# A change to a kernel

A Trainium2 kernel in raw Bass. Each change is traced through the code before it is run; then its result is given, and at the end why.

## The inputs

From the reference program:

~~~python
kernel_name = 'mk_gps_d2_gnn_r32_6c3144'
~~~

The reference program's inputs, by name, type and shape:

~~~text
x: float32 [3125, 256]
src: int32 [50000]
dst: int32 [50000]
edge_weight: float32 [50000]
L0_gnn_Ws: float32 [4, 256, 64]
L0_gnn_bs: float32 [4, 64]
L0_gnn_aw: float32 [4, 129]
L0_gnn_ab: float32 [4]
L0_mix_W_qkv: float32 [256, 768]
L0_mix_b_qkv: float32 [768]
L0_mix_W_out: float32 [256, 256]
L0_mix_b_out: float32 [256]
L0_ffn_gate_w: float32 [256, 16]
L0_ffn_gate_b: float32 [16]
L0_ffn_w1: float32 [16, 256, 512]
L0_ffn_b1: float32 [16, 512]
L0_ffn_w2: float32 [16, 512, 256]
L0_ffn_b2: float32 [16, 256]
L0_ffn_gamma: float32 [256]
L0_ffn_beta: float32 [256]
L1_gnn_W: float32 [256, 256]
L1_gnn_att_src: float32 [4, 64]
L1_gnn_att_dst: float32 [4, 64]
L1_gnn_bias: float32 [256]
L1_mix_w_norm1: float32 [256]
L1_mix_w_qkv: float32 [256, 768]
L1_mix_w_out: float32 [256, 256]
L1_mix_b_out: float32 [256]
L1_mix_w_norm2: float32 [256]
L1_ffn_Wr: float32 [256, 8]
L1_ffn_br: float32 [8]
L1_ffn_W1: float32 [8, 256, 512]
L1_ffn_b1: float32 [8, 512]
L1_ffn_W2: float32 [8, 512, 256]
L1_ffn_b2: float32 [8, 256]
L1_ffn_gamma: float32 [256]
L1_ffn_beta: float32 [256]
~~~

## The kernel

This version passes the check below. Parts that the changes do not touch are left out, as marked.

~~~python
from contextlib import ExitStack
import concourse.bass as bass
from concourse import mybir
F32 = mybir.dt.float32
I32 = mybir.dt.int32
U32 = mybir.dt.uint32
BF16 = mybir.dt.bfloat16
ALU = mybir.AluOpType
ACT = mybir.ActivationFunctionType
AX = mybir.AxisListType.X
P = 128
NN = 3125
NP = 125
TN = 25
D = 256
DC = D // P
H = 4
HD = D // H
# ... lines 19 to 30 left out
G1_BINS = -(-NN // B1)
G1_N = (NE + G1_BINS * (P - 1)) // P
G1_N += -G1_N % 8
W1 = HD + 1
ROW1 = H * W1 + H
TB = 5
NB = TN // TB
# ... lines 38 to 62 left out
class Order:
    def __init__(self, eng, sem):
        self.eng, self.sem, self.n, self.off = eng, sem, 0, None
# ... lines 66 to 71 left out
    def settle(self):
        self.eng.wait_ge(self.sem, self.value())
    def settle_alone(self):
        wait_alone(self.eng, self.sem, self.value())
# ... lines 76 to 80 left out
def wait_alone(eng, sem, value):
    eng.wait_ge(sem, value)
    if not isinstance(value, int):
        eng.nop(nofuse=True)
# ... lines 85 to 114 left out
def group_bins(o, bin_of, column, reached, ps_column, ps_row, iota_groups, nbins, ngroups, s_col, s_row, done):
    o.eng.sem_inc(s_col, 1)
# ... lines 117 to 123 left out
def turn_starts(nc, pe, start, ps_column, ps_row, reached, ident, one, nbins, ngroups, s_col, s_row, done):
    pe.wait_ge(s_col, 2 * done + 1)
    n = start.shape[0]
    nc.tensor.transpose(ps_column[0:nbins, 0:n], start[:, 0:nbins], ident[0:n, 0:n]).then_inc(s_row, 1)
    pe.wait_ge(s_col, 2 * done + 2)
    nc.tensor.matmul(ps_row[0:1, 0:ngroups], one[0:nbins, 0:1], reached[0:nbins, 0:ngroups], start=True, stop=True).then_inc(s_row, 1)
# ... lines 130 to 165 left out
def keep_transposed(act, sem, xT, ps):
    flat = xT.rearrange("p t c n -> p (t c n)")
    act.activation(flat[:, 0:4 * DC * NP].rearrange("p (b n) -> p b n", b=2), ps[:, 0:2, 0:2 * DC * NP], ACT.Copy)
    act.activation(flat[:, 4 * DC * NP:], ps[:, 2, 0:DC * NP], ACT.Copy).then_inc(sem, 1)
# ... lines 170 to 175 left out
        for at, sem, value in stops:
# ... lines 177 to 202 left out
def scatters_landed(pool, s_scat, count):
    for half in range(2):
        pool.wait_ge(s_scat[half], 16 * sum(t // RUN % 2 == half for t in range(count)))
class Memory:
# ... lines 207 to 214 left out
    def ps(self, name, shape, dt=F32):
        bank = self.ctx.enter_context(self.nc.psum_tensor(f"{self.stage}_{name}", [P, 512], dt))
        size = 1
        for n in shape[1:]:
            size *= n
        flat = bank[0:shape[0], 0:size]
        return flat if len(shape) == 2 else flat.rearrange("p (a b) -> p a b", a=shape[1])
    def banks(self, name, n, dt=F32):
        return self.ctx.enter_context(self.nc.psum_tensor(f"{self.stage}_{name}", [P, n, 512], dt))
    def sem(self, name):
        self.sems.append(self.nc.alloc_semaphore(f"{self.stage}_{name}"))
        return self.sems[-1]
def stage_project0(nc, a, k):
    with ExitStack() as ctx:
# ... lines 229 to 272 left out
        wout = m.sb("wout", [P, DC, D])
        bout = m.sb("bout", [NP, D])
# ... lines 275 to 347 left out
        s_mix = m.sem("mixed")
# ... lines 349 to 353 left out
        def _(sp):
# ... lines 355 to 371 left out
            sp.dma_start(bout[:], a["L0_mix_b_out"].partition_broadcast(NP)).then_inc(s_w, 16)
# ... lines 373 to 381 left out
            sp.sem_inc(s_tab, 16)
# ... lines 383 to 389 left out
        def _(pool):
# ... lines 391 to 398 left out
            nc.gpsimd.memset(k["ident"][:], 0.0).then_inc(s_const, 1)
            nc.gpsimd.memset(k["before"][:], 1.0).then_inc(s_const, 1)
            nc.gpsimd.memset(k["one"][:], 1.0).then_inc(s_const, 1)
# ... lines 402 to 417 left out
        def _(act):
# ... lines 419 to 421 left out
            def keep_xT(t):
                wait_alone(act, s_xT, t + 1)
                nc.scalar.activation(xT[:], ps_T[:, 0:DC, 0:NP], ACT.Copy).then_inc(s_xTs, 1)
            def step(t, last):
# ... lines 426 to 429 left out
                for j in range(2):
                    nc.scalar.activation(qkc[:, j, :], qk[:, j, :], ACT.Copy, accum_out=sums[:, j:j + 1]).then_inc(s_sum, 1)
# ... lines 432 to 436 left out
                act.sem_inc(s_sq, 1)
# ... lines 438 to 444 left out
            act.sem_inc(s_sq, 1)
# ... lines 446 to 450 left out
            nc.scalar.activation(kvT[:].rearrange("p a d -> p (a d)"), ps_T[:].rearrange("p a d -> p (a d)"), ACT.Copy).then_inc(s_kvTs, 1)
            act.wait_ge(s_kw, 1)
            nc.scalar.activation(kw[:], ps_mix[:], ACT.Copy).then_inc(s_kws, 1)
            def keep_qvT(t):
                act.wait_ge(s_qvT, t + 1)
                act.wait_ge(s_mix, max(t, 1))
                nc.scalar.activation(qvT[:, t % 2], turned[t % 2][:, :, 0:NP], ACT.Copy).then_inc(s_qvTs, 1)
# ... lines 458 to 460 left out
        def _(dve):
# ... lines 462 to 488 left out
            dve.sem_inc(s_cnt, 1)
# ... lines 490 to 545 left out
            dve.sem_inc(s_var, 1)
            for b in range(0, TN * R1, RB):
                rank_count_bins(o, bin_of1[:], cnt, mask, k["iota"], b, RB)
                dve.sem_inc(s_tally, 1)
            o.settle()
            dve.sem_inc(s_cnt, 1)
# ... lines 552 to 638 left out
            dve.sem_inc(s_mixd, 1)
            def mix(t, b):
                xt = row_of(k["x"], t)
                wait_alone(dve, s_mix, t + 2)
# ... lines 643 to 650 left out
        def _(pe):
            mm = nc.tensor.matmul
# ... lines 653 to 655 left out
            mm(ps_rank[:, 1, 0:G0_BINS], k["one"][:], cnt[:, 0:G0_BINS], start=True, stop=True).then_inc(s_base, 1)
# ... lines 657 to 664 left out
                    last = nc.tensor.transpose(ps_T[:, c, 0:NP], xn[:, c * P:(c + 1) * P], k["ident"][0:NP, 0:NP])
# ... lines 666 to 684 left out
            pe.sem_inc(s_kv, 1)
            pe.wait_ge(s_cnt, 2)
            mm(ps_rank[:, 0, :], k["before"][:], cnt[:], start=True, stop=True)
            mm(ps_rank[:, 1, :], k["one"][:], cnt[:], start=True, stop=True).then_inc(s_base, 1)
# ... lines 689 to 705 left out
                    last = nc.tensor.transpose(pT[:, b, c * P:(c + 1) * P], kv[:, c, b * P:(b + 1) * P], k["ident"][:])
# ... lines 707 to 713 left out
            pe.sem_inc(s_mix, 1)
# ... lines 715 to 719 left out
                        last = nc.tensor.transpose(turned[t % 2][:, j * DC + c, 0:NP], rows[:, t, c * P:(c + 1) * P], k["ident"][0:NP, 0:NP])
                last.then_inc(s_qvT, 1)
            def mix(t):
# ... lines 723 to 728 left out
                last.then_inc(s_mix, 1)
# ... lines 730 to 736 left out
def stage_edges0(nc, a, k):
    with ExitStack() as ctx:
# ... lines 739 to 787 left out
        s_sc = m.sem("scores")
# ... lines 789 to 807 left out
        def _(sp):
# ... lines 809 to 817 left out
        def _(pool):
# ... lines 819 to 838 left out
        def _(dve):
# ... lines 840 to 845 left out
            def scores(s, q, i):
# ... lines 847 to 853 left out
                nc.vector.tensor_tensor(sc, sc, rows[:, q * 2:q * 2 + 2, D:], ALU.add).then_inc(s_sc, 1)
# ... lines 855 to 880 left out
            v.tensor_copy(identb[:], k["ident"][:]).then_inc(s_pick, 1)
# ... lines 882 to 907 left out
            dve.sem_inc(s_srck, 1)
            peeled = o.n
            def step(s, q, i):
# ... lines 911 to 917 left out
                if not over:
# ... lines 919 to 921 left out
                    if first and s == AHEAD:
# ... lines 923 to 926 left out
                        dve.sem_inc(s_digits, 1)
# ... lines 928 to 935 left out
        def _(act):
            def evacuate(s, q):
                act.wait_ge(s_T, s + 1)
                nc.scalar.activation(hotT[:, q % 2], ps_T[q % 2][0:NP, :, 0:P], ACT.Copy).then_inc(s_Tk, 1)
            def keep(s, q):
                block_of = act.value_load(k["bin0"][0:1, bass.ds(s, 1)], min_val=0, max_val=G0_BINS - 1)
# ... lines 942 to 945 left out
            def step(s, q, i):
                if i is not None:
                    act.wait_ge(s_sc, s + 1)
# ... lines 949 to 962 left out
            nc.scalar.activation(turned[:], ps_A[0:G0_BINS, 1, 0:H * NP].rearrange("p (h n) -> p h n", h=H), ACT.Copy).then_inc(s_turnk, 1)
            act.wait_ge(s_const, 2 + H)
            act.sem_inc(s_keep, RING)
# ... lines 966 to 969 left out
        def _(pe):
            def transpose(s, q):
                pe.wait_ge(s_hot, s + 1)
                for j in range(2):
                    halves = hot[:, q * 2 + j, :].bitcast(BF16).rearrange("p (n b) -> p n b", b=2)
                    last = nc.tensor.transpose(ps_T[q % 2][0:NP, j, 0:P], halves[:, :, 1], identb[:])
                last.then_inc(s_T, 1)
# ... lines 977 to 1010 left out
            nc.tensor.matmul(ps_A[:, 0, 0:GROUPS], k["one"][0:1, :], bins[:], start=True, stop=True).then_inc(s_bin, 1)
# ... lines 1012 to 1026 left out
def stage_gate(nc, a, k):
    with ExitStack() as ctx:
# ... lines 1029 to 1052 left out
        earlier = m.sb("earlier", [NP, E0])
# ... lines 1054 to 1082 left out
        def _(sp):
# ... lines 1084 to 1087 left out
        def _(act):
# ... lines 1089 to 1097 left out
            nc.scalar.activation(k["b1T"][:], ps_b[:, 0:E0 * F0 // P], ACT.Copy).then_inc(s_bk, 1)
# ... lines 1099 to 1108 left out
        def _(dve):
# ... lines 1110 to 1118 left out
            def measure(u):
# ... lines 1120 to 1124 left out
                dve.sem_inc(s_var, 1)
# ... lines 1126 to 1131 left out
            def keep_logits(u):
# ... lines 1133 to 1137 left out
                dve.sem_inc(s_Lk, 1)
# ... lines 1139 to 1183 left out
            dve.sem_inc(s_cnt, 1)
            o.done(v.tensor_tensor_scan(earlier[:], k["one"][0:NP, 0:E0], cnt[:], 0.0, ALU.mult, ALU.add))
# ... lines 1186 to 1210 left out
        def _(pe):
            pe.wait_ge(s_w, 16 * 3)
            nc.tensor.transpose(ps_b[:, 0:E0 * F0 // P], b1r[:], k["ident"][0:E0 * F0 // P, 0:E0 * F0 // P]).then_inc(s_b, 1)
# ... lines 1214 to 1219 left out
                        last = nc.tensor.transpose(place[:, c, :], rows[:, u * TB + j, c * P:(c + 1) * P], k["ident"][0:NP, 0:NP])
# ... lines 1221 to 1237 left out
            nc.tensor.matmul(ps_rank[0:NP, 0, :], k["before"][0:NP, 0:NP], cnt[:], start=True, stop=True)
            nc.tensor.matmul(ps_rank[0:NP, 1, :], k["one"][0:NP, 0:NP], cnt[:], start=True, stop=True).then_inc(s_base, 1)
            turn_starts(nc, pe, start, ps_T[:, 0], ps_T[:, 1], reached, k["ident"], k["one"], E0, X_N + 2, s_col, s_row, 0)
def stage_experts(nc, a, k):
    with ExitStack() as ctx:
# ... lines 1243 to 1282 left out
        s_h = m.sem("hidden_made")
# ... lines 1284 to 1288 left out
        def turns(eng, step, count=X_N):
# ... lines 1290 to 1303 left out
        def _(pool):
# ... lines 1305 to 1316 left out
        def _(sp):
# ... lines 1318 to 1353 left out
        def _(act):
            def keep_x(s, q):
                act.wait_ge(s_xT, s + 1)
                nc.scalar.activation(xT[:, q % 2], ps_x[q % 2][:], ACT.Copy).then_inc(s_xTk, 1)
            def copy_w1(s):
                e = expert(act, s)
                if after(s, 1):
                    wait_alone(act, s_h, s)
                else:
                    act.wait_ge(s_col, PLANE)
                nc.scalar.activation(w1[:].rearrange("p c f -> p (c f)"), k["w1"][:, bass.ds(e, 1), :, :].rearrange("p a c f -> p (a c f)"),
                                     ACT.Copy).then_inc(s_w1, 1)
# ... lines 1366 to 1382 left out
        def _(dve):
# ... lines 1384 to 1389 left out
            dve.sem_inc(s_digits, 1)
# ... lines 1391 to 1408 left out
            def keep_h(s, q):
                e = expert(dve, s)
                wait_alone(dve, s_h, s + 1)
# ... lines 1412 to 1429 left out
        def _(pe):
# ... lines 1431 to 1433 left out
                    last = nc.tensor.transpose(ps_x[q % 2][:, c, :], xs[:, q, c * P:(c + 1) * P], k["ident"][:])
                last.then_inc(s_xT, 1)
            def first_product(s, q):
# ... lines 1437 to 1442 left out
                last.then_inc(s_h, 1)
# ... lines 1444 to 1471 left out
def stage_project1(nc, a, k):
    with ExitStack() as ctx:
# ... lines 1474 to 1477 left out
        w, qT, kvz, rms, x, rows = k["w_p1"], k["qT"], k["kvz"], k["rms"], k["x"], k["normed"]
# ... lines 1479 to 1481 left out
        att = m.sb("att", [P, 2, D])
# ... lines 1483 to 1497 left out
        lin = m.sb("lin", [NP, TB, H * W1])
# ... lines 1499 to 1510 left out
        ps_T = m.banks("ps_T", 3)
        ps_p = m.banks("ps_p", 2)
        ps_v = m.banks("ps_v", 2)
        ps_kv = m.ps("ps_kv", [P, DC * (P + 1)])
# ... lines 1515 to 1527 left out
        s_q = m.sem("q_made")
# ... lines 1529 to 1542 left out
        s_sc = m.sem("score_rows")
# ... lines 1544 to 1552 left out
        def _(sp):
            for j, name in enumerate(("L1_gnn_att_src", "L1_gnn_att_dst")):
                sp.dma_start(att[:, j, :], a[name].rearrange("h o -> (h o)").partition_broadcast(P)).then_inc(s_w, 16)
# ... lines 1556 to 1565 left out
            extra = B1 * G1_BINS - NN
            sp.dma_start(k["table1"][NN:B1 * G1_BINS, :], zrow[0:extra, :]).then_inc(s_zero, 16)
            sp.dma_start(k["score1"][NN:, :], zrow[0:extra, 0:2 * H]).then_inc(s_zero, 16)
            sp.dma_start(k["table1"][B1 * G1_BINS:, :], zrow[:]).then_inc(s_zero, 16)
            to = k["table1"][0:NN, :].rearrange("(p t) d -> p t d", p=NP)
            for t in range(TN):
                sp.wait_ge(s_vxk, t + 1)
                sp.dma_start(to[:, t, 0:H * W1], lin[:, t % TB, :]).then_inc(s_tab, 16)
            sp.wait_ge(s_sc, 1)
            for rows_ in (slice(0, EVEN), slice(EVEN, NP)):
                sp.dma_start(to[rows_, :, H * W1:], score[rows_, :, 0:H]).then_inc(s_zero, 16)
# ... lines 1577 to 1583 left out
        def _(pool):
# ... lines 1585 to 1605 left out
        def _(act):
# ... lines 1607 to 1612 left out
            def normalise(u):
                act.wait_ge(s_back, u + 1)
                for j, t in enumerate(columns(u)):
                    last = nc.scalar.activation(rows[:, t, :], x[:, t, :], ACT.Identity, scale=unroots[:, u, 1, j:j + 1], bias=back[:, t:t + 1])
                last.then_inc(s_xn, 1)
            def keep_tile(t, j):
                act.wait_ge(s_vx, t + 1)
                nc.scalar.activation(lin[:, j, :].rearrange("p (h c) -> p h c", h=H)[:, :, 0:HD],
                                     ps_v[0:NP, t % 2, 0:D].rearrange("p (h c) -> p h c", h=H), ACT.Copy, scale=rms[:, t:t + 1])
                nc.scalar.activation(score[:, t, :], ps_v[0:NP, t % 2, D:D + 2 * H], ACT.Copy, scale=rms[:, t:t + 1]).then_inc(s_vxk, 1)
                act.wait_ge(s_low, t + 1)
                nc.scalar.activation(low[:, j, :], low[:, j, :], ACT.Exp)
                nc.scalar.activation(val[:, j, :, 0:P], ps_p[0:NP, t % 2, D:].rearrange("p (c n) -> p c n", c=DC), ACT.Copy).then_inc(s_exp, 1)
            def project(u):
# ... lines 1627 to 1633 left out
                for j, t in enumerate(columns(u)):
# ... lines 1635 to 1644 left out
            for c in range(DC):
                last = nc.scalar.activation(w[:, c, 0:3 * D], w[:, c, 0:3 * D], ACT.Copy, scale=n1[:, c:c + 1])
# ... lines 1647 to 1653 left out
        def _(dve):
# ... lines 1655 to 1714 left out
            def project(u):
# ... lines 1716 to 1721 left out
                dve.wait_ge(s_q, n)
# ... lines 1723 to 1760 left out
            def clear(n):
                size = G1_BINS * (W1 + 1) // 3
# ... lines 1763 to 1767 left out
            for c in range(DC):
                for j in range(2):
                    o.settle()
                    o.done(v.tensor_tensor(wprod[:], w[:, c, 3 * D:4 * D], att[:, j, :], ALU.mult))
# ... lines 1772 to 1774 left out
            dve.sem_inc(s_wa, 1)
# ... lines 1776 to 1805 left out
            dve.sem_inc(s_sc, 1)
# ... lines 1807 to 1809 left out
            for c in range(DC):
                o.done(v.tensor_tensor(kvz[:, c, 0:P], kvs_of[c][:, 0:P], same[:], ALU.mult))
                o.done(v.tensor_scalar(kvz[:, c, P:], heads, kvs_of[c][:, P:], None, ALU.mult))
# ... lines 1813 to 1820 left out
        def _(pe):
            mm = nc.tensor.matmul
# ... lines 1823 to 1825 left out
            mm(ps_kv, zrow[:, 0:P], w[:, 0, 0:DC * (P + 1)], start=True, stop=False, skip_group_check=True)
            def state(t):
                pe.wait_ge(s_k, t + 1)
                for c in range(DC):
                    last = mm(kvs_of[c], key[:, t % TB, c * P:(c + 1) * P], val[:, t % TB, c, :], start=False, stop=False, skip_group_check=True)
                last.then_inc(s_kv, 1)
            def turn(u):
# ... lines 1833 to 1835 left out
                for j, place in enumerate(tile_places(ps_T)):
                    for c in range(DC):
                        last = nc.tensor.transpose(place[:, c, :], rows[:, u * TB + j, c * P:(c + 1) * P], k["ident"][0:NP, 0:NP])
                last.then_inc(s_xT, 1)
            def queries(u):
                pe.wait_ge(s_xTk, u + 1)
                for part, t0, n, bank, at in PIECES:
                    for c in range(DC):
                        last = mm(ps_T[:, bank, at:at + n * NP].rearrange("p (t n) -> p t n", t=n), w[:, c, part * P:(part + 1) * P],
                                  xT[:, t0:t0 + n, c, :], start=c == 0, stop=c == DC - 1)
                last.then_inc(s_q, 1)
            for u in range(NB):
# ... lines 1848 to 1851 left out
                for j, t in enumerate(columns(u)):
                    if t >= 2:
                        pe.wait_ge(s_k, t - 1)
                    for c in range(DC):
                        last = mm(ps_p[0:NP, t % 2, :], xT[:, j, c, :], w[:, c, D:3 * D], start=c == 0, stop=c == DC - 1)
# ... lines 1857 to 1859 left out
                    for c in range(DC):
                        last = mm(ps_v[0:NP, t % 2, 0:D + 2 * H], xT[:, j, c, :], w[:, c, 3 * D:], start=c == 0, stop=c == DC - 1)
# ... lines 1862 to 1865 left out
            mm(ps_kv, zrow[:, 0:P], w[:, 0, 0:DC * (P + 1)], start=False, stop=True, skip_group_check=True).then_inc(s_kv, 1)
            pe.wait_ge(s_l, 1)
            nc.tensor.transpose(ps_T[0:H, 0, 0:NP], least[:], k["ident"][0:NP, 0:NP]).then_inc(s_lT, 1)
            pe.wait_ge(s_l, 2)
            mm(ps_T[:, 1, 0:H], leastb[:], k["ident"][0:H, 0:H], start=True, stop=True).then_inc(s_lT, 1)
def stage_edges1(nc, a, k):
    with ExitStack() as ctx:
        m = Memory(nc, ctx, "e1")
        TG = 8
# ... lines 1875 to 1878 left out
        SPLIT = 3
        HALF = TG // 2
        PARTS = [slice(0, G1_BINS // 2), slice(G1_BINS // 2, G1_BINS)]
        MIXED = (TN - 1) // 2
        wout, bout, n2, normed, kvz = k["wout_p1"], k["bout_p1"], k["n2"], k["normed"], k["kvz"]
        spare = k["record1"].rearrange("p e f -> p (e f)")
        att = spare[0:NP, 0:D]
        attT = spare[:, D:D + DC * NP].rearrange("p (c n) -> p c n", c=DC)
# ... lines 1887 to 1893 left out
        nodes = m.sb("nodes", [P, G1_BINS, 2 * H])
        to = m.sb("to", [P, G1_BINS])
        own = m.sb("own", [P, G1_BINS])
        ownrow = k["q_room"][:, 0:G1_BINS * W1].rearrange("p (k w) -> p k w", k=G1_BINS)
        acc = k["sums1"].rearrange("p (b w) -> p b w", b=G1_BINS)
        at = G1_BINS * (W1 + 1)
        state = k["room"][:, at:at + RING * TG * (W1 + 1)].rearrange("p (j q w) -> p j q w", j=RING, q=TG)
        at += RING * TG * (W1 + 1)
# ... lines 1902 to 1905 left out
        turned = m.sb("turned", [G1_BINS, 2, P])
        left = m.sb("left", [P, G1_N])
        pick = left[0:G1_BINS]
# ... lines 1909 to 1920 left out
        scale = m.sb("scale", [P, RING, TG])
        tos3 = m.sb("tos3", [P, SPLIT, G1_N], BF16)
        z3 = m.sb("z3", [P, SPLIT, TG], BF16)
        spreads = m.sb("spreads", [P, TG, 2, SPLIT, H], BF16)
        found = m.sb("found", [P, 2 * TG, H])
        score = m.sb("score", [P, TG, H])
        ex = m.sb("ex", [P, TG, H])
        zend = m.sb("zend", [P, 2, G1_BINS])
# ... lines 1929 to 1938 stand in the diff
        s_const = m.sem("const_ready")
        s_binT = m.sem("block_scores_turned")
        s_binTk = m.sem("block_scores_turned_kept")
        s_bin = m.sem("blocks_spread")
        s_pick = m.sem("picks_ready")
        s_tos = m.sem("tile_scores")
        s_rows = [m.sem(f"rows{j}") for j in range(RING)]
        s_hot = m.sem("one_hot")
        s_hot4 = m.sem("one_hot_over_heads")
        s_hT = m.sem("one_hot_T")
        s_hTk = m.sem("one_hot_T_kept")
# ... lines 1950 to 1953 left out
        s_sc = m.sem("scores")
        s_ex = m.sem("exponentials")
        s_wt = m.sem("weights")
        s_scale = m.sem("scales")
        s_agg = m.sem("added_up")
        s_acc = m.sem("accumulated")
        s_keep = m.sem("sums_kept")
        s_end = m.sem("own_differences")
        s_oe = m.sem("own_exponentials")
# ... lines 1963 to 1969 stand in the diff
        s_att = m.sem("mix_rows")
        s_attT = m.sem("mix_rows_turned")
        s_attTk = m.sem("mix_rows_turned_kept")
        s_mix = m.sem("mix_outputs")
        s_h = m.sem("mix_added")
        s_x = m.sem("x_added")
        s_sq = m.sem("mix_squares")
        s_var = m.sem("mix_variance")
# ... lines 1978 to 1995 left out
        def known(i):
            return isinstance(i, int)
        def mixing(i, j, u, odd, even):
            if not known(i):
                (odd if j % 2 == 0 else even)(u * 2 + j // 2)
            elif i % 2:
                odd((i - 1) // 2)
            else:
                even((i - 2) // 2)
        def a_tile(t):
            return not known(t) or 0 <= t < TN
        def row_of(t3, t):
            return t3[:, bass.ds(t, 1), :].rearrange("p a d -> p (a d)")
        def sums_of(j):
            return ps_A2[:, j % 2 * 2:j % 2 * 2 + 2]
# ... lines 2011 to 2013 left out
        def _(sp):
            by_lane = k["score1"].rearrange("(n k) c -> n (k c)", n=B1)
            rows_of = k["table1"][0:B1 * G1_BINS, :].rearrange("(n k) d -> n k d", n=B1)
# ... lines 2017 to 2019 left out
            sp.wait_ge(s_num, TN)
            for h in range(H):
                sp.dma_start(ownrow[h * B1:(h + 1) * B1], rows_of[:, :, h * W1:(h + 1) * W1]).then_inc(s_own, 16)
            for n, part in enumerate(PARTS):
# ... lines 2024 to 2028 left out
        def _(pool):
# ... lines 2030 to 2045 left out
        def _(dve):
# ... lines 2047 to 2055 left out
            def mark(i, j, u):
                dve.wait_ge(s_rows[j], 128 * (u + 1 + (j == RING - 1)))
                dve.wait_ge(s_hot, i + 1)
                v.tensor_tensor(by_head(marked[:]), over_heads(j), spread(rows[:, j, :, H * W1:].unsqueeze(3), P, TG, H, B1),
                                ALU.mult).then_inc(s_mk, 1)
            def scores(i, j):
                sc = score[:]
                wait_alone(dve, s_S, i + 1)
                o.done(v.tensor_reduce(found[:], ps_S.rearrange("p x (c h) -> p x h c", c=SPLIT), AX, ALU.add))
                to_and_top = found[:].rearrange("p (t a) h -> p t a h", a=2)
                o.settle()
                o.done(v.tensor_tensor(sc, rows[:, j, :, H * W1:], to_and_top[:, :, 0], ALU.add))
# ... lines 2068 to 2070 left out
                v.tensor_tensor(sc, sc, to_and_top[:, :, 1], ALU.subtract).then_inc(s_sc, 1)
            def ready_to_add(i, j):
                wait_alone(dve, s_scale, i + 1)
                if not (known(i) and i < RING):
                    wait_alone(dve, s_keep, (i - RING + 1) * TG)
                v.tensor_copy(state[:, j, :, W1], tiles_of(tops, i, 1))
                wait_alone(dve, s_agg, i + 1)
            def add_tile(i, j, q):
                before = state[:, j, q - 1, 0:W1] if q else state[:, (j - 1) % RING, TG - 1, 0:W1]
                if not (known(i) and i == 0 and q == 0):
                    dve.wait_ge(s_acc, i * TG + q)
                v.scalar_tensor_tensor(state[:, j, q, 0:W1], before, scale[:, j, q:q + 1], sums_of(j)[:, q // HALF, q % HALF * W1:(q % HALF + 1) * W1],
# ... lines 2083 to 2087 left out
            def in_head_column(out, parts):
                shape = [P, TG, SPLIT, H]
                return v.tensor_tensor(out, spread(parts.rearrange("p c t -> p t c").unsqueeze(3), *shape),
                                       spread(headsel[:].unsqueeze(1).unsqueeze(1), *shape), ALU.mult)
            def raise_tops(i, add):
                to_i = tiles_of(tos, i)
                o.done(in_head_column(spreads[:, :, 0], tos3[:, :, bass.ds(i * TG, TG)]))
                wait_alone(dve, s_mT, i + 1)
                o.done(v.tensor_reduce(most[:].rearrange("p (b t) -> p b t", b=2),
                                       ps_mT[:].rearrange("p b (t e) -> p b t e", t=HALF), AX, ALU.max))
                add(0)
# ... lines 2099 to 2106 stand in the diff
                o.done(v.tensor_tensor(z[:, 0, :], tiles_of(tops, i), to_i, ALU.add))
                o.done(v.tensor_tensor(z[:, 1, :], tiles_of(tops, i, 1), to_i, ALU.add))
                add(3)
                o.settle()
                o.done(v.scalar_tensor_tensor(z[:], z[:], 0.2, z[:], ALU.mult, ALU.max))
                add(4)
                o.settle()
                o.done(v.tensor_copy(z3[:, 0], z[:, 1, :]))
# ... lines 2115 to 2120 left out
                o.settle_alone()
# ... lines 2122 to 2127 left out
                o.settle_alone()
                dve.sem_inc(s_spr, 1)
# ... lines 2130 to 2141 left out
            o.done(v.tensor_copy(bins[:], k["bin1"][:]))
# ... lines 2143 to 2145 left out
            v.tensor_copy(identb[:], k["ident"][:]).then_inc(s_const, 1)
# ... lines 2147 to 2152 left out
            v.tensor_copy(acc[:, :, W1], own[:]).then_inc(s_const, 1)
            dve.wait_ge(s_bin, 1)
            spread_bins = ps_mT[:, 0, 0:G1_N]
            v.tensor_scalar(pick[:], spread_bins[0:G1_BINS], k["number"][0:G1_BINS, :], None, ALU.is_equal).then_inc(s_pick, 1)
# ... lines 2157 to 2162 left out
            o.done(v.tensor_copy(tos[:], ps_A2[:, 0, 0:G1_N]))
            o.done(v.tensor_copy(owns[:], ps_A2[:, 1, 0:G1_N]))
# ... lines 2165 to 2174 left out
            def divide(t):
                wait_alone(dve, s_num, t + 1)
                v.tensor_scalar(z8[:], ps_num[:, :, P:], 1e-6, None, ALU.add).then_inc(s_den, 1)
# ... lines 2178 to 2181 left out
                v.tensor_tensor(att.rearrange("p (c h n) -> p c h n", c=DC, h=4), ps_num[:, :, 0:P].rearrange("p c (h n) -> p c h n", h=4),
                                spread(z8[:].unsqueeze(3), *parts), ALU.mult).then_inc(s_att, 1)
            def add_mix(t):
                wait_alone(dve, s_mix, t + 1)
                v.scalar_tensor_tensor(row_of(normed, t), row_of(normed, t), rms[:, bass.ds(t, 1)], ps_out, ALU.mult, ALU.add).then_inc(s_h, 1)
                wait_alone(dve, s_h, t + 1)
                v.tensor_tensor(row_of(k["x"], t), row_of(k["x"], t), row_of(normed, t), ALU.add).then_inc(s_x, 1)
            def add_gbias(u):
                if u == 0:
                    dve.wait_ge(s_x, TN)
# ... lines 2192 to 2202 stand in the diff
                adds = not (known(i) and i < 2)
                def add(q):
                    if adds:
                        add_tile(i - 2, two_before, q)
                if not over:
                    mark(i, j, u)
                if not (known(i) and (i < 1 or i > TURNS)):
                    scores(i - 1, before)
                if not over:
                    one_hot(i + 1, (j + 1) % RING)
                if not (known(i) and (i < 1 or i > TURNS)):
# ... lines 2214 to 2216 left out
                if not over:
                    raise_tops(i, add)
                    mixing(i, j, u, odd, even)
                    if known(i) and GBIAS_FROM <= i < GBIAS_FROM + NB:
# ... lines 2221 to 2230 left out
            o.done(v.tensor_tensor(zend[:, 1, :], acc[:, :, W1], to[:], ALU.add))
# ... lines 2232 to 2237 left out
            for part in PARTS:
                own_part, sums = ownrow[:, part, :], acc[:, part, 0:W1]
                w = acc[:, part, HD:W1]
                n = part.stop - part.start
                o.done(v.tensor_tensor(own_part, own_part, spread(own[:, part].unsqueeze(2), P, n, W1), ALU.mult))
# ... lines 2243 to 2254 left out
            dve.wait_ge(s_x, TN)
            for t in range(TN):
                o.done(v.scalar_tensor_tensor(normed[:, t, :], normed[:, t, :], rs[:, t:t + 1], n2, ALU.mult, ALU.mult))
            o.settle()
            o.done(v.tensor_tensor(k["x"][:], k["x"][:], normed, ALU.add))
        @block.scalar
        def _(act):
            def keep_hot(i, j):
# ... lines 2263 to 2271 stand in the diff
                                         ACT.Copy).then_inc(s_keep, 1)
            def over_heads(i, q):
                wait_alone(act, s_hot, i + 1)
                nc.scalar.activation(hot4[:, q % 2].rearrange("p t (h n) -> p t h n", h=H), spread(hot[:, q].unsqueeze(2), P, TG, H, B1),
                                     ACT.Copy).then_inc(s_hot4, 1)
            def stage_q(t):
                if not (known(t) and t == 0):
# ... lines 2279 to 2299 stand in the diff
                if u is not None:
                    over_heads(i + 1, (j + 1) % RING)
                if not (known(i) and i < 3):
                    keep_sums(i - 3, (j - 3) % RING)
                if u is not None:
                    mixing(i, j, u, odd, even)
                    keep_hot(i + 1, (j + 1) % RING)
# ... lines 2307 to 2309 left out
            nc.scalar.activation(turned[:], ps_mT[0:G1_BINS, 1, 0:2 * P].rearrange("p (a b) -> p a b", a=2), ACT.Copy).then_inc(s_binTk, 1)
# ... lines 2311 to 2319 left out
        def _(pe):
            mm = nc.tensor.matmul
            def turn_hot(i, j):
                wait_alone(pe, s_hot4, i + 1)
                if not (known(i) and i == 0):
                    wait_alone(pe, s_hTk, i)
# ... lines 2326 to 2328 left out
            def turn_marked(i):
                wait_alone(pe, s_mk, i + 1)
                for q in range(TG):
                    last = nc.tensor.transpose(ps_mT[:, q // HALF, q % HALF * P:(q % HALF + 1) * P], marked[:, q, :], k["ident"][:])
                last.then_inc(s_mT, 1)
            def add_up(i, j):
                wait_alone(pe, s_wt, i + 1)
                for q in range(TG):
                    at = q % HALF * W1
                    for h in range(H):
                        last = mm(sums_of(j)[h * B1:(h + 1) * B1, q // HALF, at:at + W1], weight[:, q, h * B1:(h + 1) * B1],
                                  rows[:, j, q, h * W1:(h + 1) * W1], start=True, stop=True)
                last.then_inc(s_agg, 1)
            def spread_to_edges(i, j):
                wait_alone(pe, s_spr, i + 1)
                wait_alone(pe, s_hTk, i + 1)
                for q in range(TG):
                    last = mm(ps_S[:, 2 * q:2 * q + 2, :].rearrange("p a x -> p (a x)"), hotT[:, j % 2, q, :], spreads[:, q].rearrange("p a c h -> p (a c h)"),
                              start=True, stop=True)
# ... lines 2348 to 2385 stand in the diff
            for n, t in enumerate((to, own)):
                last = nc.tensor.transpose(ps_mT[0:G1_BINS, 1, n * P:(n + 1) * P], t[:], k["ident"][:])
            last.then_inc(s_binT, 1)
            pe.wait_ge(s_binTk, 1)
            pe.wait_ge(s_pick, 1)
            for n in range(2):
                last = mm(ps_A2[:, n, 0:G1_N], turned[:, n, :], pick[:], start=True, stop=True)
            last.then_inc(s_tos, 1)
            turn_hot(0, RING - 1)
            turns(pe, step, range(1))
def stage_ffn1(nc, a, k, out):
    with ExitStack() as ctx:
# ... lines 2398 to 2412 left out
        added = m.sb("added", [NP, D])
# ... lines 2414 to 2447 left out
        ps_T = m.banks("ps_T", 3)
        ps_h2 = m.banks("ps_h", 2)
        ps_h = [ps_h2[:, 0, 0:3 * NP], ps_h2[:, 1, 0:3 * NP], ps_T[:, 0, 0:3 * NP], ps_T[:, 1, 0:3 * NP]]
        ps_y = [m.ps(f"ps_y{i}", [P, D]) for i in range(2)]
        ps_r = m.banks("ps_r", 1)[:, 0, :]
        ps_total, ps_logit, ps_share = ps_r[:, 0:DC], ps_r[0:1, 16:16 + E1], ps_r[:, 32:32 + TOPK]
        ps_b1, ps_of, ps_b2 = ps_y[1][:, 0:E1 * FC], ps_r[0:E1, 128:128 + NP], ps_r[0:NP, 256:256 + D]
        s_att = [m.sem(f"attended{u}") for u in range(NB)]
# ... lines 2456 to 2482 left out
        s_h = m.sem("hidden_made")
# ... lines 2484 to 2499 left out
        def _(sp):
            attended = k["attended1"][0:NN, :].rearrange("(p t) d -> p t d", p=NP)
            for u in range(NB):
                for half in HALVES:
                    sp.dma_start(rows[half, group(u), :], attended[half, group(u), :]).then_inc(s_att[u], 16)
# ... lines 2505 to 2515 left out
            for n, (begin, end) in enumerate(ENDS):
# ... lines 2517 to 2521 left out
        def _(pool):
            for u in range(NB):
                pool.wait_ge(s_xn, u + 1)
                for t in columns(u):
# ... lines 2526 to 2529 left out
                    nc.gpsimd.tensor_tensor(added[:], rows[:, 0, :] if t == 1 else added[:], rows[:, t, :], ALU.add).then_inc(s_add, 1)
        @block.scalar
        def _(act):
# ... lines 2533 to 2550 left out
            for n, row in enumerate((route[:], route[:], share[:, 1:2])):
# ... lines 2552 to 2555 left out
            e = [act.value_load(expert[0:1, r:r + 1], min_val=0, max_val=E1 - 1) for r in range(TOPK)]
            nc.scalar.activation(w1[:, 1].rearrange("p c f -> p (c f)"), of_w1[:, bass.ds(e[1], 1), :].rearrange("p a n -> p (a n)"),
                                 ACT.Copy).then_inc(s_c1b, 1)
            act.wait_ge(s_b1k, 1)
            for r in range(TOPK):
                nc.scalar.activation(b1[:, r, :], b1_all[:, bass.ds(e[r], 1), :].rearrange("p a c -> p (a c)"), ACT.Copy).then_inc(s_b1c, 1)
# ... lines 2562 to 2568 left out
            def hidden(u):
                if u >= 2:
                    act.wait_ge(s_y, (u - 1) * TB)
                for f in range(FF):
                    for b, (j, n) in enumerate(HB):
                        i = u * PER + f * len(HB) + b
                        act.wait_ge(s_h, i + 1)
# ... lines 2576 to 2588 left out
        def _(dve):
# ... lines 2590 to 2602 left out
            def add(u):
                dve.wait_ge(s_att[u], 32)
# ... lines 2605 to 2669 left out
            e = [dve.value_load(expert[0:1, r:r + 1], min_val=0, max_val=E1 - 1) for r in range(TOPK)]
# ... lines 2671 to 2683 left out
            dve.sem_inc(s_tot, 1)
# ... lines 2685 to 2708 left out
            for n, (begin, end) in enumerate(ENDS):
# ... lines 2710 to 2725 left out
        def _(pe):
            mm = nc.tensor.matmul
            one = k["one"]
            def turn(u):
                if u:
                    pe.wait_ge(s_xTk, u)
                for j, place in enumerate(tile_places(ps_T)):
                    for c in range(DC):
                        last = nc.tensor.transpose(place[:, c, :], rows[:, u * TB + j, c * P:(c + 1) * P], k["ident"][0:NP, 0:NP])
                last.then_inc(s_xT, 1)
            pe.wait_ge(s_w, 16 * 4)
            nc.tensor.transpose(ps_b1, b1_rows[:], k["ident"][0:E1 * FC, 0:E1 * FC]).then_inc(s_b1, 1)
# ... lines 2738 to 2741 left out
            for c in range(DC):
                last = mm(ps_total[:, c:c + 1], added[:, c * P:(c + 1) * P], one[0:NP, 0:1], start=True, stop=True)
            last.then_inc(s_sum, 1)
            pe.wait_ge(s_tot, 1)
            for c in range(DC):
                last = mm(ps_logit, total[:, c:c + 1], wr[:, c, :], start=c == 0, stop=c == DC - 1)
# ... lines 2748 to 2750 left out
            def first_product(u):
                for f in range(FF):
                    for b, (j, n) in enumerate(HB):
# ... lines 2754 to 2760 left out
                        for c in range(DC):
                            last = mm(ps_h[i % 4][:, 0:n * NP].rearrange("p (t n) -> p t n", t=n), w1[:, f // FC, c, f % FC * P:(f % FC + 1) * P],
                                      xT[:, u * TB + j:u * TB + j + n, c, :], start=c == 0, stop=c == DC - 1)
                        last.then_inc(s_h, 1)
            def second_product(u):
                pe.wait_ge(s_hk, (u + 1) * PER)
                for j, t in enumerate(columns(u)):
                    if t >= 2:
                        pe.wait_ge(s_yk, t - 1)
                    for f in range(FF):
                        last = mm(ps_y[t % 2][0:NP, :], hT[u % 2][:, f, j, :], w2[:, f // FC, f % FC, :], start=f == 0, stop=f == FF - 1)
# ... lines 2772 to 2775 left out
            mm(ps_share, one[0:1, :], share[:], start=True, stop=True)
            mm(ps_of, share_of[:], one[0:1, 0:NP], start=True, stop=True).then_inc(s_sh, 1)
            pe.wait_ge(s_shk, 1)
            mm(ps_b2, weight_of[:], b2_all[:], start=True, stop=True).then_inc(s_b2, 1)
# ... lines 2780 to 2785 left out
def build(nc, a, out):
    with ExitStack() as ctx:
# ... lines 2788 to 2792 left out
        k = {
# ... lines 2794 to 2797 left out
            "ident": keep("ident", [P, P]),
            "before": keep("before", [P, P]),
            "one": keep("one", [P, P]),
# ... lines 2801 to 2805 left out
            "bin1": keep("bin1", [1, G1_N], I32),
# ... lines 2807 to 2816 left out
            "table1": dram("table1", [B1 * G1_BINS + P, ROW1]),
            "plane1": dram("plane1", [P, G1_N]),
            "score1": dram("score1", [B1 * G1_BINS, 2 * H]),
            "attended1": dram("attended1", [B1 * G1_BINS, D]),
# ... lines 2821 to 2823 left out
        with ExitStack() as late:
# ... lines 2825 to 2835 left out
            for name, shape in (("wout_p1", [P, DC, D]), ("bout_p1", [NP, D]), ("n2", [NP, D]), ("gbias", [NP, D]), ("kvz", [P, DC, P + 4]),
                                ("q_room", [P, G1_BINS * W1]), ("room", [P, TOPK * TN * D]), ("rec", [P, G1_N + 8, 2]), ("plane", [P, 2, G1_N])):
# ... lines 2838 to 2840 left out
            with nc.sbuf_tensor("w_p1", [P, DC, 4 * D + 2 * H], F32) as w_p1:
# ... lines 2842 to 2866 left out
~~~

## The check

Each version is built for the chip and then run in the instruction-level simulator with its race detector on. The run must end, and the outputs must be finite and agree with the reference within bounds. A version can fail by a data race, a semaphore race, a deadlock, NaN or inf, wrong values, a read of memory that it has not written, or a refusal by the build. The simulator fills memory that was never written with NaN and refuses most reads of bytes that still belong to an earlier tile.

## Change 1, to the kernel above

~~~diff
--- before.py
+++ after.py
@@ -1929,10 +1929,12 @@
         ps_hT1 = m.banks("ps_hT", 1)
         ps_hT = ps_hT1[:, 0, :].bitcast(BF16).rearrange("p (t e) -> p t e", t=TG)
         ps_mT = m.banks("ps_mT", 2)
-        ps_S = m.ps("ps_S", [P, 2 * TG, SPLIT * H])
+        ps_S1 = m.banks("ps_S", 1)
+        SPREADS = 2 * TG * SPLIT * H
+        ps_S = ps_S1[:, 0, 0:SPREADS].rearrange("p (x a) -> p x a", x=2 * TG)
         ps_A2 = m.banks("ps_A", 4)
-        ps_num = ps_mT[0:NP, 0, 0:DC * (P + 4)].rearrange("p (c n) -> p c n", c=DC)
-        ps_out = ps_mT[0:NP, 1, 0:D]
+        ps_num = ps_S1[0:NP, 0, SPREADS:SPREADS + DC * (P + 4)].rearrange("p (c n) -> p c n", c=DC)
+        ps_out = ps_S1[0:NP, 0, SPREADS:SPREADS + D]
         ps_attT = ps_hT1[:, 0, 0:DC * NP].rearrange("p (c n) -> p c n", c=DC)
         s_in = m.sem("nodes_in")
         s_own = m.sem("own_rows")
@@ -1963,7 +1965,6 @@
         s_done = m.sem("averaged")
         s_out = m.sem("written")
         s_q = m.sem("q_staged")
-        s_top = m.sem("marked_scores_read")
         s_num = m.sem("mix_numerators")
         s_den = m.sem("mix_denominators")
         s_rz = m.sem("mix_reciprocals")
@@ -2099,8 +2100,7 @@
                 o.settle()
                 o.done(v.tensor_tensor(most[:], most[:], tiles_of(owns, i), ALU.max))
                 add(1)
-                o.settle_alone()
-                dve.sem_inc(s_top, 1)
+                o.settle()
                 o.done(v.tensor_tensor_scan(tiles_of(tops, i, 1), tiles_of(same, i), most[:], column(tops, i * TG), ALU.mult, ALU.max))
                 add(2)
                 o.settle()
@@ -2192,11 +2192,11 @@
                 xs = k["x"][:, u * TB:(u + 1) * TB, :]
                 o.done(v.tensor_tensor(xs, xs, spread(gbias.unsqueeze(1), NP, TB, D), ALU.add))
             def odd(t):
+                if a_tile(t - 2):
+                    add_mix(t - 2)
+            def even(t):
                 if a_tile(t):
                     divide(t)
-            def even(t):
-                if a_tile(t):
-                    add_mix(t)
             def step(i, j, u):
                 over = u is None
                 before, two_before = (j - 1) % RING, (j - 2) % RING
@@ -2263,9 +2263,11 @@
                 act.wait_ge(s_hT, i + 1)
                 nc.scalar.activation(hotT[:, j % 2], ps_hT[:], ACT.Copy).then_inc(s_hTk, 1)
             def keep_sums(i, j):
+                _, blocks = nc.values_load_multi_w_load_instructions(
+                    k["bin1"][0:1, bass.ds(i * TG, TG)], engines=[mybir.EngineType.Activation], min_val=0, max_val=G1_BINS - 1,
+                    skip_runtime_bounds_check_because="each is a count of blocks begun, less one")
                 wait_alone(act, s_acc, i * TG + TG)
-                for q in range(TG):
-                    block_of = act.value_load(k["bin1"][0:1, bass.ds(i * TG + q, 1)], min_val=0, max_val=G1_BINS - 1)
+                for q, block_of in enumerate(blocks):
                     if not (known(i) and i == 0 and q == 0):
                         wait_alone(act, s_keep, i * TG + q)
                     nc.scalar.activation(acc[:, bass.ds(block_of, 1), :].rearrange("p a w -> p (a w)"), state[:, j, q, :],
@@ -2279,21 +2281,25 @@
                     wait_alone(act, s_num, t)
                 nc.scalar.activation(q, k["qT"][:, bass.ds(t, 1), :, :].rearrange("p a c n -> p (a c) n"), ACT.Copy).then_inc(s_q, 1)
             def keep_attT(t):
-                if a_tile(t):
-                    wait_alone(act, s_attT, t + 1)
-                    nc.scalar.activation(attT, ps_attT, ACT.Copy).then_inc(s_attTk, 1)
+                wait_alone(act, s_attT, t + 1)
+                nc.scalar.activation(attT, ps_attT, ACT.Copy).then_inc(s_attTk, 1)
             def add_squares(t):
                 wait_alone(act, s_h, t + 1)
                 nc.scalar.activation(square, row_of(normed, t), ACT.Square, accum_out=k["ms"][:, bass.ds(t, 1)]).then_inc(s_sq, 1)
+            def turned_mix(t):
+                if a_tile(t):
+                    keep_attT(t)
             def odd(t):
-                if a_tile(t - 1):
-                    add_squares(t - 1)
+                if a_tile(t):
+                    stage_q(t)
             def even(t):
-                if a_tile(t + 1):
-                    stage_q(t + 1)
+                if a_tile(t - 2):
+                    add_squares(t - 2)
+            def nothing(t):
+                pass
             def step(i, j, u):
                 if u is not None:
-                    mixing(i, j, u, lambda t: None, keep_attT)
+                    mixing(i, j, u, nothing, lambda t: turned_mix(t - 1))
                 if not (known(i) and (i < 1 or i > TURNS)):
                     act.wait_ge(s_sc, i)
                     nc.scalar.activation(ex[:], score[:], ACT.Exp).then_inc(s_ex, 1)
@@ -2348,38 +2354,48 @@
                 last.then_inc(s_S, 1)
             def step(i, j, u):
                 if u is not None:
+                    mixing(i, j, u, nothing, lambda t: turn_mix(t - 1, i))
                     turn_marked(i)
-                    mixing(i, j, u, lambda t: None, room_for_hot)
+                    mixing(i, j, u, lambda t: outputs(t - 2, i), lambda t: numerators(t, i))
+                    mixing(i, j, u, nothing, lambda t: turned_mix_kept(t - 1))
                     turn_hot(i + 1, (j + 1) % RING)
                 if not (known(i) and i < 1):
                     add_up(i - 1, (j - 1) % RING)
                 if u is not None:
-                    mixing(i, j, u, lambda t: numerators(t, i), lambda t: outputs(t, i))
+                    mixing(i, j, u, lambda t: added(t - 2), divided)
                     spread_to_edges(i, j)
-                    mixing(i, j, u, lambda t: turn_mix(t, i), lambda t: None)
-            def room_for_hot(t):
-                if a_tile(t):
-                    wait_alone(pe, s_attTk, t + 1)
             def numerators(t, i):
                 if a_tile(t):
-                    wait_alone(pe, s_top, i + 1)
                     wait_alone(pe, s_q, t + 1)
+                    wait_alone(pe, s_sc, i)
                     for c in range(DC):
                         last = mm(ps_num[:, c, :], q[:, c, :], kvz[:, c, :], start=True, stop=True)
                     last.then_inc(s_num, 1)
             def turn_mix(t, i):
                 if a_tile(t):
                     wait_alone(pe, s_att, t + 1)
-                    wait_alone(pe, s_hTk, i + 2)
+                    wait_alone(pe, s_hTk, i + 1)
                     for c in range(DC):
                         last = nc.tensor.transpose(ps_attT[:, c, :], att[:, c * P:(c + 1) * P], k["ident"][0:NP, 0:NP])
                     last.then_inc(s_attT, 1)
             def outputs(t, i):
                 if a_tile(t):
-                    wait_alone(pe, s_top, i + 1)
+                    wait_alone(pe, s_attTk, t + 1)
+                    wait_alone(pe, s_sc, i)
                     for c in range(DC):
                         mm(ps_out, attT[:, c, :], wout[:, c, :], start=c == 0, stop=False)
                     mm(ps_out, k["one"][0:1, 0:NP], bout[0:1, :], start=False, stop=True).then_inc(s_mix, 1)
+            def turned_mix_kept(t):
+                if a_tile(t):
+                    wait_alone(pe, s_attTk, t + 1)
+            def divided(t):
+                if a_tile(t):
+                    wait_alone(pe, s_att, t + 1)
+            def added(t):
+                if a_tile(t):
+                    wait_alone(pe, s_h, t + 1)
+            def nothing(t):
+                pass
             pe.wait_ge(s_const, 1)
             mm(ps_mT[:, 0, 0:G1_N], k["one"][0:1, :], bins[:], start=True, stop=True).then_inc(s_bin, 1)
             pe.wait_ge(s_const, 2)
~~~

### Trace

1. Hunks in order.
   - PSUM: `ps_S` becomes columns 0:192 of the one bank `ps_S1`. `ps_num` and `ps_out` leave the `ps_mT` banks for columns from 192 of that bank.
   - Semaphores: `s_top` goes.
   - `raise_tops`: `settle_alone` plus an increment becomes `o.settle()`.
   - DVE: odd turns do `add_mix(t - 2)`, even turns `divide(t)`.
   - ACT `keep_sums`: eight `value_load`s become one multi-load of `k["bin1"]`.
   - ACT mixing: `stage_q(t)` on odd turns, `keep_attT(t - 1)` and `add_squares(t - 2)` on even ones.
   - PE: the mix pieces are reordered, with waits on `s_sc`, `s_att`, `s_h` and `s_attTk`.

2. Sizes. SPREADS = 2·8·3·4 = 192. `ps_num` needs 2·132 = 264 columns and ends at 456. `ps_out` ends at 448. Both fit in 512 fp32, one bank. Banks total 1+2+1+4 = 8, as before. `ps_S` keeps strides 12 and 1, so `ps_S[:, 2 * q:2 * q + 2, :]` still flattens to 24 contiguous columns.

3. Turn numbers. `turn_hot(0, RING - 1)` puts turn 0 in the last slot, and even `j` is called odd, so turn 1 has j=0. In known turns, i=1 gives odd(0), i=2 even(0), i=3 odd(1), i=4 even(1), i=5 odd(2). Tile t is therefore staged at 2t+1, multiplied and divided at 2t+2, turned and kept at 2t+4, put out and added at 2t+5, and squared at 2t+6.

4. Can a runtime turn call a tile of -1 or -2? `a_tile` lets every unknown t through. `turns` likely peels one round. With a ring of four the loop then begins at u=1, i=5, t=2, and t-2 = 0. The body of `turns` and `RING` are left out. `keep_sums(i - 3)` and `add_tile(i - 2)` carry guards for known turns only, so turns 0 to 2 at least must be peeled already, which agrees. With `MIXED` = 12 as the round where known turns resume, the last loop tile is 23, and tile 24 falls at i=49 and 50 in known code.

5. Does PE write the shared bank while DVE reads `ps_S`? Take i=6, t=2. DVE runs `scores(5)`: it waits for `s_S` 6, reduces `ps_S` into `found`, settles, and its last subtract raises `s_sc` to 6. PE's `numerators(2, 6)` waits for `s_sc` ≥ 6. On odd i=7, `outputs(1, 7)` waits for `s_sc` ≥ 7. The `ps_S` contents of the previous turn are already in SBUF by then. Ordered.

6. Does `spread_to_edges(i)` write the bank while DVE reads a mix result? On i=6 `divided(2)` waits for `s_att` ≥ 3, and that increment sits on the second and last read of `ps_num`. On i=7 `added(1)` waits for `s_h` ≥ 2, which sits on the only read of `ps_out`. Those waits precede the spread in PE order, so neither the bank rule nor the bytes are broken.

7. Accumulation bits. The Trainium skill's PSUM page says a first matmul clears the bits of the whole bank in the quadrants it writes. The only group of several matmuls here is `ps_out`: c=0, c=1, then the bias row, issued back to back with nothing else between them. The numerators and spreads are single matmuls. Cleared bits leave data alone, so no sum is lost.

8. The `ps_hT` bank. On i=6, `turn_mix(1, 6)` waits for `s_hTk` ≥ 7, meaning one-hots 0 to 6 have been copied out, so ACT has finished the bank. `turned_mix_kept(1)` waits for `s_attTk` ≥ 2 before `turn_hot(7)`. ACT's `keep_attT(1)` leads its turn 6 and needs only `s_attT`. Lowering the wait from i+2 to i+1 matches the move ahead of `turn_hot(i + 1)`.

9. Single buffers.
   - `att`: `turn_mix(t - 1)` precedes `numerators(t)` on PE, and `divide(t)` waits for `s_num`. Matmuls complete in order, so the read is over.
   - `attT`: `outputs(t - 1)` runs at 2t+3, and `turn_mix(t)` at 2t+4 raises the `s_attT` that ACT needs before rewriting it.
   - `q`: `stage_q(t)` at 2t+1 waits for `s_num` ≥ t, which `numerators(t - 1)` gives at 2t.

10. Is there a cycle at even i=6?
   - PE runs turn_mix(1), needing `s_att` 2 from DVE turn 4; turn_marked needs `mark`; numerators needs `s_sc` 6 and `s_q` 3, the latter from ACT turn 5. It then waits for ACT's attT copy, and for hot4 from `one_hot(7)`. `add_up(5)` follows, then `divided(2)`.
   - DVE runs mark, scores, one_hot, the middle work, raise_tops (needing turn_marked), then divide. It needs no PE product issued after `divided`; `ready_to_add(4)` wants `s_agg` 5, from `add_up(4)` on turn 5.
   - ACT's `keep_sums(3)` needs adds made on DVE turn 5, and `add_squares(0)` needs `s_h` 1 from turn 5.
   - At i=7, `outputs(1)` comes before `added(1)`, and DVE's add_mix sits after raise_tops. `spread_to_edges(7)` wants `s_spr`, raised earlier. No cycle.

11. Removing `s_top`. It kept PE from writing `ps_mT` before the maximum was read. `ps_mT` now holds only marked scores in the loop, and `turn_marked(i + 1)` waits for `s_mk` i+2, from a DVE instruction after the settled reduce. `o.settle()` still precedes the scan that reads `most`. It now leads straight into an instruction with several runtime offsets; that is a builder question, though other settles here precede runtime tiles as well.

12. `keep_sums`. The load asks for eight words at i·TG, and `enumerate(blocks)` gives the same q order. `bin1` was filled before this stage and is only read. Loading it ahead of the `s_acc` wait touches no changing byte. Each copy still waits for the previous `s_keep`. Eight live values on ACT replace eight successive ones; the loader's own limit is not printed.

13. The tail. `add_mix(24)` moves from i=50 to i=53, and `add_squares(24)` to i=54. `add_gbias(0)` waits for `s_x` ≥ 25 on DVE itself, so `GBIAS_FROM` must be at least 53, and TURNS, with `NB` = 5 such turns, at least 58. Both are left out. If `GBIAS_FROM` were 51 or 52, DVE would wait for its own later increment and hang. If it counts back from TURNS, which depends on the unprinted `NE`, there may be room. Nothing printed shows a shortage. The own-row DMA waits for `s_num` 25, one turn later, harmless.

14. Weighing. No printed ordering fault was found. The riskiest new access is the mix product in the bank of `ps_S`, closed by `wait_alone(pe, s_sc, i)` on one side and `divided`/`added` on the other. What remains is the unseen tail constants, a possible hang, and the multi-load. The forecast is a pass.

Verdict before the run: it passes the check (chance of passing: 80 in 100).

### Result

The version passed the check. It also gave the right result on a Trainium2 chip.

## Why change 1 passed

A near version failed with a data race:

~~~text
PsumBankConflict: PSUM bank conflict (core 0): DVE READ(e1_ps_A) and the earlier PE WRITE(e1_ps_A) both use PSUM bank 6, partitions 0-31, and nothing orders them: the earlier instruction is PE instruction #3518 and engine DVE is only synchronized with PE instructions through #3517.
Prior Instruction I-18441 :  PE Matmult wait:S[e1_q_staged]>=1 out=[dt.float32@e1_ps_A_set+1284:[[2048, 125], [1, 132]]] in=[dt.float32@kvz_set:[[264, 128], [1, 132]], dt.float32@keep_record1_set+506:[[782, 128], [1, 125]]] start_tensor_calc=True stop_tensor_calc=True tile_size=(128, 128) tile_position=(0, 0) 
[cut]
~~~

From that version to this one (the hunks that bear on the fault; one other is left out):

~~~diff
--- before.py
+++ after.py
@@ -1934,8 +1934,7 @@
         ps_S = ps_S1[:, 0, 0:SPREADS].rearrange("p (x a) -> p x a", x=2 * TG)
         ps_A2 = m.banks("ps_A", 4)
-        SUMS = HALF * W1
-        ps_num = ps_A2[0:NP, 2:4, SUMS:SUMS + P + 4]
+        ps_num = ps_S1[0:NP, 0, SPREADS:SPREADS + DC * (P + 4)].rearrange("p (c n) -> p c n", c=DC)
         ps_out = ps_S1[0:NP, 0, SPREADS:SPREADS + D]
-        ps_attT = ps_A2[:, 0, SUMS:SUMS + DC * NP].rearrange("p (c n) -> p c n", c=DC)
+        ps_attT = ps_hT1[:, 0, 0:DC * NP].rearrange("p (c n) -> p c n", c=DC)
         s_in = m.sem("nodes_in")
         s_own = m.sem("own_rows")
@@ -2351,42 +2355,46 @@
             def step(i, j, u):
                 if u is not None:
+                    mixing(i, j, u, nothing, lambda t: turn_mix(t - 1, i))
                     turn_marked(i)
-                    mixing(i, j, u, odd, even)
+                    mixing(i, j, u, lambda t: outputs(t - 2, i), lambda t: numerators(t, i))
+                    mixing(i, j, u, nothing, lambda t: turned_mix_kept(t - 1))
                     turn_hot(i + 1, (j + 1) % RING)
                 if not (known(i) and i < 1):
                     add_up(i - 1, (j - 1) % RING)
                 if u is not None:
+                    mixing(i, j, u, lambda t: added(t - 2), divided)
                     spread_to_edges(i, j)
-            def later(t):
-                return not (known(t) and t == 0)
-            def numerators(t):
-                wait_alone(pe, s_q, t + 1)
-                if later(t):
-                    wait_alone(pe, s_att, t)
-                for c in range(DC):
-                    last = mm(ps_num[:, c, :], q[:, c, :], kvz[:, c, :], start=True, stop=True)
-                last.then_inc(s_num, 1)
-            def turn_mix(t):
-                wait_alone(pe, s_att, t + 1)
-                if later(t):
-                    wait_alone(pe, s_attTk, t)
-                for c in range(DC):
-                    last = nc.tensor.transpose(ps_attT[:, c, :], att[:, c * P:(c + 1) * P], k["ident"][0:NP, 0:NP])
-                last.then_inc(s_attT, 1)
-            def outputs(t):
-                wait_alone(pe, s_attTk, t + 1)
-                if later(t):
-                    wait_alone(pe, s_h, t)
-                for c in range(DC):
-                    mm(ps_out, attT[:, c, :], wout[:, c, :], start=c == 0, stop=False)
-                mm(ps_out, k["one"][0:1, 0:NP], bout[0:1, :], start=False, stop=True).then_inc(s_mix, 1)
-            def odd(t):
-                if a_tile(t - 2):
-                    outputs(t - 2)
-            def even(t):
-                if a_tile(t - 1):
-                    turn_mix(t - 1)
+            def numerators(t, i):
                 if a_tile(t):
-                    numerators(t)
+                    wait_alone(pe, s_q, t + 1)
+                    wait_alone(pe, s_sc, i)
+                    for c in range(DC):
+                        last = mm(ps_num[:, c, :], q[:, c, :], kvz[:, c, :], start=True, stop=True)
+                    last.then_inc(s_num, 1)
+            def turn_mix(t, i):
+                if a_tile(t):
+                    wait_alone(pe, s_att, t + 1)
+                    wait_alone(pe, s_hTk, i + 1)
+                    for c in range(DC):
+                        last = nc.tensor.transpose(ps_attT[:, c, :], att[:, c * P:(c + 1) * P], k["ident"][0:NP, 0:NP])
+                    last.then_inc(s_attT, 1)
+            def outputs(t, i):
+                if a_tile(t):
+                    wait_alone(pe, s_attTk, t + 1)
+                    wait_alone(pe, s_sc, i)
+                    for c in range(DC):
+                        mm(ps_out, attT[:, c, :], wout[:, c, :], start=c == 0, stop=False)
+                    mm(ps_out, k["one"][0:1, 0:NP], bout[0:1, :], start=False, stop=True).then_inc(s_mix, 1)
+            def turned_mix_kept(t):
+                if a_tile(t):
+                    wait_alone(pe, s_attTk, t + 1)
+            def divided(t):
+                if a_tile(t):
+                    wait_alone(pe, s_att, t + 1)
+            def added(t):
+                if a_tile(t):
+                    wait_alone(pe, s_h, t + 1)
+            def nothing(t):
+                pass
             pe.wait_ge(s_const, 1)
             mm(ps_mT[:, 0, 0:G1_N], k["one"][0:1, :], bins[:], start=True, stop=True).then_inc(s_bin, 1)
~~~

The riskiest access is the numerator product, written in the bank that DVE reads as `ps_S`. `wait_alone(pe, s_sc, i)` closes one side: at turn 2, `numerators(0, 2)` needs `s_sc` ≥ 2, which `scores(1)` raises only after its reduce of `ps_S` has been settled. `divided` closes the other: `s_att` ≥ 1 comes with the last read of `ps_num`, before `spread_to_edges(2, j)` writes the bank.

The near version put `ps_num` at `ps_A2[0:NP, 2:4, SUMS:SUMS + P + 4]`. With `W1` = 65, SUMS is 260, and the message's offset 1284 is 2·512 + 260: index 2 of `ps_A`, bank 6. Its wait `S[e1_q_staged]>=1` marks tile 0, so turn 2. On that turn DVE adds tile group 0 from slot 3, and `sums_of(3)` is also `ps_A` indices 2 and 3. The columns differ, the bank does not, and `numerators(t)` waited for `s_q` but not for those DVE reads. The reader is therefore likely `add_tile(0, 3, q)`; the message names only a DVE read.

The message and the Trainium skill's PSUM page give the deciding rule: engines must be ordered per bank and quadrant, even at disjoint columns.

The trace in hindsight. The forecast was right. Steps 5 and 6 decided it, by checking the shared bank on both sides: `s_sc` before the product, `s_att` or `s_h` before the next spread. The recount agrees: 192 + 264 = 456, 192 + 256 = 448, eight banks, and tile t at turns 2t+1, 2t+2, 2t+4, 2t+5 and 2t+6. Step 4 rested on a guess about `turns`; steps 12 and 13 left the multi-load's limit and the values of `GBIAS_FROM` and `TURNS` open. The pass settles those for this build: the load was accepted, and the tail did not hang with `add_mix(24)` at turn 53. It also settles step 11's builder question about `o.settle()` before the scan.

To carry over. When a matmul output moves into spare columns of a PSUM bank, list every other engine's access to that bank in the same turn. For each, find the wait that orders it before the new write, and the one that orders the new reads before the bank's next write.
